# A change to a kernel

A Trainium2 kernel in raw Bass. Each change is traced through the code before it is run; then its result is given, and at the end why.

## The inputs

From the reference program:

~~~python
kernel_name = 'mk_prb_d1_jaxref_r4_4ffff2'
~~~

The reference program's inputs, by name, type and shape:

~~~text
L0_attn_x: float32 [16, 512, 256]
L0_attn_log_lambda: float32 [64]
L0_attn_B_w: float32 [64, 256]
L0_attn_C_w: float32 [256, 64]
L0_attn_D_skip: float32 [256]
L0_attn_ssm_norm_w: float32 [256]
L0_attn_ffn_norm_w: float32 [256]
L0_attn_w1: float32 [688, 256]
L0_attn_w2: float32 [256, 688]
L0_attn_w3: float32 [688, 256]
L0_ffn_gate_w: float32 [32, 256]
L0_ffn_gate_bias: float32 [32]
L0_ffn_w_gate: float32 [32, 128, 256]
L0_ffn_w_up: float32 [32, 128, 256]
L0_ffn_w_down: float32 [32, 256, 128]
L0_ffn_sh_gate: float32 [256, 256]
L0_ffn_sh_up: float32 [256, 256]
L0_ffn_sh_down: float32 [256, 256]
~~~

## The kernel

This version passes the check below. Parts that the changes do not touch are left out, as marked.

~~~python
from contextlib import ExitStack
import concourse.bass as bass
from concourse import mybir
P = 128
F32 = mybir.dt.float32
BF16 = mybir.dt.bfloat16
U32 = mybir.dt.uint32
ALU = mybir.AluOpType
ACT = mybir.ActivationFunctionType
AX_X = mybir.AxisListType.X
ds = bass.ds
D = 256
DC = D // P
N_STATE = 64
D_FF = 688
FT = -(-D_FF // P)
E = 32
NG = 8
# ... lines 19 to 22 left out
SHARED = 256
# ... lines 24 to 26 left out
ACCS = 4
ROW = D + 2
WEXP = 3 * D
GT = 4
G = GT * P
def is_(i, n):
    return isinstance(i, int) and i == n
class Steps:
    def __init__(self, eng, sem):
        self.eng, self.sem, self.base, self.n = eng, sem, 0, 0
    def done(self, ins):
        ins.then_inc(self.sem, 1)
        self.n += 1
    def wait(self):
        self.eng.wait_ge(self.sem, self.base + self.n)
    def enter(self, i, per):
        self.start = (self.base, self.n, per)
        self.base, self.n = self.base + self.n + i * per, 0
    def leave(self, count):
        base, n, per = self.start
        assert self.n == per, (self.n, per)
        self.base, self.n = base + n + count * per, 0
def build(nc, x, log_lambda, BT, CT, D_skip, ssm_w, ssm_w_col, ffn_w_col, w13T, w2T, gateT, gate_bias, wexp,
          shguT, shdT, out):
    T = x.shape[0]
    NT = T // P
    GROUPS = T // G
    NTILE = T * K // P + E
    NSLOT = NTILE * P
    PAIRS = NTILE // 2
    RING = 8
    CH = FT + SHARED // P
# ... lines 59 to 66 left out
    sorted_rows = nc.dram_tensor("sorted_rows", [NSLOT + P, ROW], F32).ap()
    accs = [nc.dram_tensor(f"acc{a}", [T + P, D], F32).ap() for a in range(ACCS)]
    tile_expert_dram = nc.dram_tensor("tile_expert_dram", [P * TE_C], U32).ap()
    with ExitStack() as ctx:
        def sb(name, shape, dt=F32):
            return ctx.enter_context(nc.sbuf_tensor(name, shape, dt))
        def sem(name):
            return ctx.enter_context(nc.semaphore(name))
        big = sb("big", [P, E * WEXP])
        xs = big[:, 0:NT * D].rearrange("p (t d) -> p t d", d=D)
# ... lines 77 to 80 left out
        w13 = sb("w13", [P, 2, DC, D_FF])
        w2 = sb("w2", [P, FT, D])
        shgu = sb("shgu", [P, 2, DC, SHARED])
        shd = sb("shd", [P, SHARED // P, D])
        bT = sb("bT", [P, DC, N_STATE])
        cT = sb("cT", [N_STATE, D])
        gT = sb("gT", [P, DC, E])
        skip_w = sb("skip_w", [P, D])
        ssmw_row = sb("ssmw_row", [P, D])
        ssmw_col = sb("ssmw_col", [P, DC])
        ffnw_col = sb("ffnw_col", [P, DC])
        bias_row = sb("bias_row", [P, E])
        loglam = sb("loglam", [N_STATE, 1])
        lam = sb("lam", [N_STATE, 1])
        ident = sb("ident", [P, P])
        before = sb("before", [P, P], BF16)
# ... lines 97 to 100 left out
        rms_eps = sb("rms_eps", [P, 1])
        stage = sb("stage", [P, K, ROW])
        stage_idx = sb("stage_idx", [P, K], U32)
        meta = sb("meta", [P, 3, K // 2, E])
        eq, eq_w, eq_s = (meta[:, j, :, :] for j in range(3))
        pad_row = sb("pad_row", [P, ROW])
        pad_starts = sb("pad_starts", [P, E], U32)
        bn6 = sb("bn6", [P, 2, GT, 6])
        mv4 = sb("mv4", [P, 2, GT, 2])
        mv = sb("mv", [P, NT, 2])
        rstd = sb("rstd", [P, NT])
        nmr = sb("nmr", [P, NT])
        rinv = sb("rinv", [P, NT])
# ... lines 114 to 117 left out
        arena = sb("arena", [P, 13824])
        at = [0]
        def take(n):
# ... lines 121 to 129 stand in the diff
        restart_et = sb("restart_et", [P, 512], BF16)
        work = stage[:, :, :].rearrange("p k w -> p (k w)")[:, 0:W]
        sel = sb("sel", [P, W])[:, :]
        logits, masked = tables[:, 0, :], tables[:, 0, :]
        scores = tables[:, 1, :]
# ... lines 135 to 141 left out
        gs_tg, rank_tg, beats_tg = (a.rearrange("p (t g) -> p t g", g=NG) for a in (gs, rank, beats))
        flat_meta = meta[:, :, :, :].rearrange("p a k e -> p (a k e)")
        ne, ntf, endt, base, nt_f, ones_e, full_f = (flat_meta[:, j * E:(j + 1) * E] for j in range(7))
        nt_u, full_u = nt_f.bitcast(U32), full_f.bitcast(U32)
        full = flat_meta[:, 7 * E:8 * E]
        den = flat_meta[:, 8 * E:8 * E + NT]
        te_cmp = sel[:, 0:TE_C * E].rearrange("p (c e) -> p c e", e=E)
        te_f = sel[:, TE_C * E:TE_C * E + TE_C]
        tile_i = sb("tile_i", [P, TE_C], U32)
# ... lines 151 to 179 stand in the diff
        dve_step = sem("dve_step")
# ... lines 181 to 194 stand in the diff
        padded = sem("padded")
        accs_zeroed = sem("accs_zeroed")
        ranks_used = sem("ranks_used")
        ranks_ready = sem("ranks_ready")
        routing_done = sem("routing_done")
        te_ready = sem("te_ready")
        te_stored = sem("te_stored")
        te_loaded = sem("te_loaded")
        lam_ready = sem("lam_ready")
        xn_ready = sem("xn_ready")
# ... lines 205 to 218 left out
        h_made = sem("h_made")
        down_ready = sem("down_ready")
        part_ready = sem("part_ready")
        part_stored = [sem(f"part_stored{j}") for j in range(2)]
# ... lines 223 to 237 left out
        ey_stored = [sem(f"ey_stored{j}") for j in range(RING)]
        f_loaded = [sem(f"f_loaded{j}") for j in range(4)]
# ... lines 240 to 246 stand in the diff
        LATE_HALVES = [7, 8, 9]
        def staged(g, halves):
            if isinstance(g, int) and not FIRST <= g <= LAST:
# ... lines 250 to 252 left out
        def apart(eng, *waits):
            values = [v if isinstance(v, int) else eng.to_reg(v) for _, v in waits]
            eng.wait_ge(consts_made, 1)
            for (s, _), v in zip(waits, values):
                eng.wait_ge(s, v)
        def groups(eng, body, step=None, per=0):
            for g in range(3):
                body(g, g % 2)
            with eng.Fori(0, (GROUPS - 6) // 2) as it:
                if step:
                    step.enter(it, per)
                for j in range(2):
                    body(2 * it + 3 + j, 1 - j)
                if step:
# ... lines 267 to 275 stand in the diff
                for j in range(4):
                    body(4 * it + j, j)
                if step:
                    step.leave(GROUPS // 4 - 2)
            for g in range(GROUPS - 4, GROUPS):
                body(g, g % 4)
        def first_apart(eng, count, body):
            body(0)
            with eng.Fori(1, count) as i:
                body(i)
        def pairs(eng, body):
            for n in range(1, RING):
                body(n, n)
            with eng.Fori(0, PAIRS // RING - 2) as it:
                for q in range(RING):
# ... lines 291 to 296 stand in the diff
                for j in range(4):
                    if not is_(it, 0):
                        sp.wait_ge(x_loaded[j], 16 * it)
# ... lines 300 to 320 stand in the diff
                sp.dma_start(tile_expert_dram.rearrange("(p c) -> p c", c=TE_C), te_u[:, :]).then_inc(te_stored, 16)
# ... lines 322 to 333 stand in the diff
                    lo = (LAST - FIRST) * BATCH * D
                    sp.dma_start(big[:, lo:], wexp[:, lo:]).then_inc(wexp_loaded, 16)
                elif not isinstance(g, int) or FIRST <= g < LAST:
                    sp.wait_ge(stage_x[1], BATCH * (g + (1 - FIRST)))
                    sp.dma_start(big[:, ds((g - FIRST) * BATCH * D, BATCH * D)],
                                 wexp[:, ds((g - FIRST) * BATCH * D, BATCH * D)]).then_inc(wexp_loaded, 16)
# ... lines 340 to 347 stand in the diff
                        sp.wait_ge(ey_stored[q], 32 * it)
                    sp.dma_start(rows[q], sorted_rows[ds((RING * it + q) * 2 * P, 2 * P), :]
                                 .rearrange("(s p) w -> p s w", p=P)).then_inc(rows_loaded[q], 16)
            first_apart(sp, PAIRS // RING, load_rows)
            for q in range(RING):
                sp.wait_ge(ey_stored[q], 32 * (PAIRS // RING))
            def load_sums(it):
                for q in range(4):
                    if not is_(it, 0):
                        sp.wait_ge(f_summed[q], it)
# ... lines 358 to 362 left out
        def _(pool):
            step = Steps(pool, pool_step)
# ... lines 365 to 376 left out
            step.wait()
            nc.gpsimd.affine_select(out=ident[:, :], in_=ident[:, :], compare_op=ALU.not_equal, fill=1.0, base=0,
                                    pattern=[[-1, P]], channel_multiplier=1)
            nc.gpsimd.affine_select(out=before[:, :], in_=before[:, :], compare_op=ALU.is_gt, fill=0.0, base=0,
                                    pattern=[[1, P]], channel_multiplier=-1)
            nc.gpsimd.memset(restart_te.rearrange("p (t e) -> p t e", e=E)[:, :, 0:1], 0.0)
# ... lines 383 to 388 stand in the diff
                    apart(pool, (stage_x[half], i + 1), (stage_meta[half], i + 1))
                    for k in range(K // 2 * half, K // 2 * (half + 1)):
                        pool.indirect_dma_start(
                            out=sorted_rows, out_offset=bass.IndirectOffsetOnAxis(ap=stage_idx[:, k:k + 1], axis=0),
                            in_=stage[:, k, :], in_offset=None).then_inc(scattered[half], 16)
            first_apart(pool, NT, scatter_tile)
            pool.wait_ge(accs_zeroed, 16 * (ACCS + (ACCS - 1) * GROUPS))
            pool.wait_ge(part_stored[0], 16 * GROUPS // 2)
            pool.wait_ge(part_stored[1], 16 * GROUPS // 2)
            def add_results(it):
                for q in range(RING):
                    waits = [(ey_act, RING * it + (q + 1)), (ey_dve, RING * it + (q + 1))]
                    if q >= 2:
                        waits.append((ey_stored[q - 2], 32 * it + 32))
                    elif not is_(it, 0):
                        waits.append((ey_stored[q + RING - 2], 32 * it))
                    apart(pool, *waits)
                    for s in range(2):
                        pool.indirect_dma_start(
                            out=accs[(2 * q + s) % ACCS],
                            out_offset=bass.IndirectOffsetOnAxis(ap=rows[q].bitcast(U32)[:, s, D:D + 1], axis=0),
                            in_=ey[q][:, s, :], in_offset=None, compute_op=ALU.add).then_inc(ey_stored[q], 16)
            first_apart(pool, PAIRS // RING, add_results)
# ... lines 412 to 460 stand in the diff
                    last = nc.scalar.activation(xT[:, c, :], ps[:, c, :], ACT.Copy)
                last.then_inc(xT_ready, 1)
            def rms_z(n):
# ... lines 464 to 467 left out
                step.wait()
# ... lines 469 to 475 left out
            def gate_tile(g, s):
                act.wait_ge(gu_ready, CH * g + s + 1)
                if not is_(g, 0) or s >= 2:
                    act.wait_ge(h_made, CH * g + s - 1)
                m = f_rows(s)
                nc.scalar.activation(gate[s % 2][0:m, :], ps[0:m, 2 + 2 * (s % 2), :], ACT.Silu
                                     ).then_inc(gate_ready, 1)
            def stage_half(i, half):
                if is_(i, 0):
                    act.wait_ge(routing_done, 1)
                else:
                    apart(act, (scattered[half], 16 * (K // 2) * i))
                nc.scalar.activation(stage[:, K // 2 * half:K // 2 * (half + 1), 0:D],
                                     xs[:, ds(i, 1), :].to_broadcast([P, K // 2, D]), ACT.Identity,
                                     bias=nmr[:, ds(i, 1)], scale=rstd[:, ds(i, 1)]).then_inc(stage_x[half], 1)
# ... lines 491 to 504 stand in the diff
                for i, half in staged(g, LATE_HALVES):
                    stage_half(i, half)
# ... lines 507 to 512 stand in the diff
            def rT_copy(n, par):
                act.wait_ge(rposed, n + 1)
                nc.scalar.activation(rT[par], ps[:, par, :], ACT.Copy).then_inc(rT_ready, 1)
            def e_gate(n, par):
# ... lines 517 to 534 left out
            with act.Fori(0, FN // 4) as it:
                for q in range(4):
                    act.wait_ge(f_summed[q], it + 1)
# ... lines 538 to 542 left out
        def _(dve):
            step = Steps(dve, dve_step)
            tt, tsc = nc.vector.tensor_tensor, nc.vector.tensor_scalar
            def do(ins):
                step.done(ins)
                step.wait()
            def a0_stats(g, j):
                dve.wait_ge(x_loaded[j], 16 * (g // 4 + 1) if isinstance(g, int) else 4 * (g - j) + 16)
                for t in range(GT):
                    last = nc.vector.bn_stats(bn6[:, j % 2, t, :], xs[:, ds(g * GT + t, 1), :]
                                              .rearrange("p t d -> p (t d)"))
                step.done(last)
                apart(dve, (dve_step, step.base + step.n))
                for t in range(GT):
# ... lines 557 to 588 stand in the diff
                v = [sc.rearrange("p (n j) -> p n j", j=EG)[:, :, j] for j in range(EG)]
                tt(hi01, v[0], v[1], ALU.max)
# ... lines 591 to 609 stand in the diff
                      beats.unsqueeze(2).to_broadcast([P, NT * NG, EG]), ALU.mult))
            def r_top8(s):
                for j in range(2 * GT):
                    last = nc.vector.max(max8[:, s % 2, j, :], masked_te[:, 2 * GT * s + j, :])
                do(last)
                for j in range(2 * GT):
                    t = 2 * GT * s + j
                    last = nc.vector.match_replace(repl_te[:, t, :], max8[:, s % 2, j, :], masked_te[:, t, :], -1e30)
                step.done(last)
            def r_select():
                step.wait()
                tt(sel, repl, masked, ALU.not_equal).then_inc(sel_ready, 1)
            def r_order():
                dve.wait_ge(sel_ready, 1)
                do(nc.vector.tensor_tensor_scan(work, restart_te, sel, 0.0, ALU.mult, ALU.add))
                do(nc.vector.scalar_tensor_tensor(order_te, sel_te, -101.0, work_te, ALU.mult, ALU.add))
            def r_slots(b):
                r = slice(512 * b, 512 * (b + 1))
                dve.wait_ge(ranks_ready, b + 1)
                do(nc.vector.tensor_tensor_scan(work[:, r], restart_et[:, :], ps[:, 6, :], 0.0, ALU.mult, ALU.add))
                do(nc.vector.tensor_copy(ne[:, b * 512 // NT:(b + 1) * 512 // NT],
                                         work[:, r].rearrange("p (e t) -> p e t", t=NT)[:, :, NT - 1]))
                do(tt(work[:, r], work[:, r], ps[:, 6, :], ALU.subtract))
                tt(work[:, r], work[:, r], ps[:, 7, :], ALU.add).then_inc(ranks_used, 1)
            def r_bases():
# ... lines 635 to 638 left out
                do(tsc(full_u, full_u, P.bit_length() - 1, None, ALU.logical_shift_right))
                nc.vector.memset(ones_e, 1.0)
                nc.vector.tensor_copy(full, full_u)
                do(nc.vector.tensor_copy(ntf, nt_u))
                do(nc.vector.tensor_tensor_scan(endt, ones_e, ntf, 0.0, ALU.mult, ALU.add))
                do(tt(base, endt, ntf, ALU.subtract))
                do(tt(full, full, base, ALU.add))
                tsc(base, base, float(P), None, ALU.mult)
                tsc(pad_starts[:, :], full, float(P), None, ALU.mult).then_inc(starts_ready, 1)
            def r_slot_table():
                do(tt(slot_te.rearrange("p t e -> p e t"), work.rearrange("p (e t) -> p e t", t=NT),
                      base.unsqueeze(2).to_broadcast([P, E, NT]), ALU.add))
            def r_weights():
                do(tt(weight_te, scores_te, sel_te, ALU.mult))
            def r_weight_sums():
                do(nc.vector.tensor_reduce(den, weight_te, AX_X, ALU.add))
                do(tsc(den, den, 1e-20, None, ALU.add))
                do(nc.vector.reciprocal(den, den))
                do(tsc(den, den, ROUTE_SCALE, None, ALU.mult))
            def r_weight_table():
                do(tt(weight_te, weight_te, den.unsqueeze(2).to_broadcast([P, NT, E]), ALU.mult))
            def r_tile_experts():
# ... lines 661 to 663 left out
                do(nc.vector.tensor_reduce(te_f, te_cmp, AX_X, ALU.add))
                do(tsc(te_f, te_f, float(E - 1), float(WEXP), ALU.min, ALU.mult))
                do(nc.vector.tensor_copy(te_u[:, :], te_f))
                dve.sem_inc(te_ready, 1)
# ... lines 668 to 699 stand in the diff
                   rinv[:, ds(n * GT, GT)].unsqueeze(2).to_broadcast([P, GT, N_STATE]), ALU.mult
                   ).then_inc(bu_scaled, 1)
# ... lines 702 to 705 left out
            def make_x1(n, par):
# ... lines 707 to 717 left out
                dve.wait_ge(part_stored[par], 8 * (n - par))
# ... lines 719 to 725 left out
            def h_tile(g, s):
                m = f_rows(s)
                dve.wait_ge(gate_ready, CH * g + s + 1)
                tt(h[0:m, s, :], gate[s % 2][0:m, :], ps[0:m, 3 + 2 * (s % 2), :], ALU.mult).then_inc(h_made, 1)
            def stage_meta_half(i, half):
# ... lines 731 to 734 left out
                else:
                    dve.wait_ge(scattered[half], 16 * (K // 2) * i)
# ... lines 737 to 742 left out
                with nc.allow_low_precision(reason="one term of each sum isn't zero, an integer below 2**24"):
                    nc.vector.tensor_reduce(stage_idx[:, ks], eq_s, AX_X, ALU.add
                                            ).then_inc(stage_meta[half], 1)
            def finish_part(g, par):
                dve.wait_ge(down_ready, g + 1)
                for b in range(2):
                    last = tt(part[par][:, 2 * b:2 * b + 2, :], part[par][:, 2 * b:2 * b + 2, :],
                              ps[:, 6 + b, :].rearrange("p (t d) -> p t d", d=D), ALU.add)
                last.then_inc(part_ready, 1)
            def dve_group(g, par):
                more = not is_(g, GROUPS - 1)
# ... lines 754 to 760 stand in the diff
                    if more and s == 2:
                        bu_scale(g + 1)
                    if more and s == 3:
                        scan(g + 1)
                    if more and s == 4:
                        make_x1(g + 1, 1 - par)
                if more:
                    make_z(g + 1)
                route_late(g)
# ... lines 770 to 783 stand in the diff
                dve.wait_ge(eg_ready, n + 1)
                tt(eh[par], eg[par], ps[:, 2 + par, :].rearrange("p (s u i) -> p s u i", s=2, u=2)[:, :, 1, :],
                   ALU.mult).then_inc(eh_ready, 1)
# ... lines 787 to 790 left out
            def ehT_copy(n, par):
                dve.wait_ge(ehposed, n + 1)
                nc.vector.tensor_copy(ehT[par], ps[:, 4 + par, 0:2 * P]).then_inc(ehT_ready, 1)
# ... lines 794 to 801 left out
            def sum_accs(it):
                for q in range(4):
                    y = f_in[q]
                    dve.wait_ge(f_loaded[q], 16 * ACCS * (it + 1))
                    tt(y[0], y[0], y[1], ALU.add)
                    do(tt(y[2], y[2], y[3], ALU.add))
                    if not is_(it, 0):
                        dve.wait_ge(f_stored[q], 16 * it)
                    tt(f_out[q], y[0], y[2], ALU.add).then_inc(f_summed[q], 1)
            sum_accs(0)
            with dve.Fori(1, FN // 4) as it:
                step.enter(it - 1, 4)
                sum_accs(it)
                step.leave(FN // 4 - 1)
        @block.tensor
# ... lines 817 to 823 stand in the diff
                                  ident[:, :])
# ... lines 825 to 843 stand in the diff
                    pe.wait_ge(part_ready, 1)
                else:
                    pe.wait_ge(ranks_used, b)
                mm(ps[:, 6, :], ones_bf[:, :], sel_et[:, 512 * b:512 * (b + 1)], start=True, stop=True)
                mm(ps[:, 7, :], before[:, :], sel_et[:, 512 * b:512 * (b + 1)], start=True, stop=True
                   ).then_inc(ranks_ready, 1)
# ... lines 850 to 873 left out
            def gu_product(g, s):
                if not is_(g, 0) or s >= 2:
                    pe.wait_ge(h_made, CH * g + s - 1)
                m = f_rows(s)
                src = xT if s < 2 else zT
                w = shgu if s < 2 else w13
                lo = P * (s if s < 2 else s - 2)
                for u in range(2):
                    for c in range(DC):
                        last = mm(ps[0:m, 2 + 2 * (s % 2) + u, :], w[:, u, c, lo:lo + m], src[:, c, :],
                                  start=c == 0, stop=c == DC - 1)
                last.then_inc(gu_ready, 1)
            def down_product(g):
                pe.wait_ge(h_made, CH * (g + 1) - 1)
                if not is_(g, 0):
                    pe.wait_ge(part_ready, g)
                for t in range(GT):
                    for s in range(CH):
                        m = f_rows(s)
                        if t == 0 and s == CH - 1:
                            pe.wait_ge(h_made, CH * (g + 1))
                        w = shd[:, s, :] if s < 2 else w2[0:m, s - 2, :]
                        last = mm(ps[:, 6 + t // 2, (t % 2) * D:(t % 2 + 1) * D], h[0:m, s, t * P:(t + 1) * P], w,
                                  start=s == 0, stop=s == CH - 1)
                last.then_inc(down_ready, 1)
# ... lines 899 to 907 stand in the diff
                        transpose_group(g + 1, xn, xn_ready, xposed)
                    if more and s == 2:
# ... lines 910 to 912 left out
                    if more and s == 4:
                        y_product(g + 1)
# ... lines 915 to 926 stand in the diff
                pe.wait_ge(rows_loaded[q], 16 // RING * (n - q) + 16)
                for s in range(2):
                    for c in range(DC):
# ... lines 930 to 1010 left out
~~~

## The check

Each version is built for the chip and then run in the instruction-level simulator with its race detector on. The run must end, and the outputs must be finite and agree with the reference within bounds. A version can fail by a data race, a semaphore race, a deadlock, NaN or inf, wrong values, a read of memory that it has not written, or a refusal by the build. The simulator fills memory that was never written with NaN and refuses most reads of bytes that still belong to an earlier tile.

## Change 1, to the kernel above

~~~diff
--- before.py
+++ after.py
@@ -121,9 +121,25 @@
             at[0] += n
             assert at[0] <= 13824
             return arena[:, at[0] - n:at[0]]
+        xn = take(GT * D).rearrange("p (t d) -> p t d", d=D)
+        xT = take(DC * G).rearrange("p (c n) -> p c n", c=DC)
+        bu = take(GT * N_STATE).rearrange("p (t n) -> p t n", n=N_STATE)
+        hs = take(G)[0:N_STATE, :]
+        lam_b = take(G)[0:N_STATE, :]
+        x1 = take(GT * D).rearrange("p (t d) -> p t d", d=D)
+        z = take(GT * D).rearrange("p (t d) -> p t d", d=D)
+        at_zT = at[0]
+        zT = take(DC * G).rearrange("p (c n) -> p c n", c=DC)
+        at_h = at[0]
+        h = take(CH * G).rearrange("p (f n) -> p f n", n=G)
+        gate = [take(G) for _ in range(2)]
+        at_part = at[0]
+        part = [take(GT * D).rearrange("p (t d) -> p t d", d=D) for _ in range(2)]
+        at[0] = at_h
         a0_xn = [take(GT * D).rearrange("p (t d) -> p t d", d=D) for _ in range(2)]
         a0_xT = [take(DC * G).rearrange("p (c n) -> p c n", c=DC) for _ in range(2)]
-        a0_sq = [take(GT * D).rearrange("p (t d) -> p t d", d=D) for _ in range(2)]
+        a0_lT = [take(G)[0:E, :] for _ in range(2)]
+        assert at[0] <= at_part
         spare = big[:, NT * D + 3 * W:]
         sel_et = spare[:, 0:W // 2].bitcast(BF16)
         restart_te = spare[:, W // 2:W].bitcast(BF16)
@@ -151,29 +167,23 @@
         tile_f = sb("tile_f", [P, TE_C])
         max8 = sb("max8", [P, 2, GT * 2, K])
         at[0] = 0
-        xn = take(GT * D).rearrange("p (t d) -> p t d", d=D)
-        xT = take(DC * G).rearrange("p (c n) -> p c n", c=DC)
-        zT = take(DC * G).rearrange("p (c n) -> p c n", c=DC)
-        bu = take(GT * N_STATE).rearrange("p (t n) -> p t n", n=N_STATE)
-        hs = take(G)[0:N_STATE, :]
-        lam_b = take(G)[0:N_STATE, :]
-        x1 = take(GT * D).rearrange("p (t d) -> p t d", d=D)
-        z = take(GT * D).rearrange("p (t d) -> p t d", d=D)
-        part = [take(GT * D).rearrange("p (t d) -> p t d", d=D) for _ in range(2)]
-        h = take(CH * G).rearrange("p (f n) -> p f n", n=G)
-        gate = [take(G) for _ in range(2)]
-        at[0] = 0
         rows = [take(2 * ROW).rearrange("p (s w) -> p s w", w=ROW) for _ in range(RING)]
         rT = [take(2 * D) for _ in range(2)]
+        assert at[0] <= at_zT
+        at[0] = at_zT
         eg = [take(2 * INNER).rearrange("p (s i) -> p s i", i=INNER) for _ in range(2)]
         eh = [take(2 * INNER).rearrange("p (s i) -> p s i", i=INNER) for _ in range(2)]
+        assert at[0] <= at_h
+        at[0] = at_h
         ehT = [take(2 * P) for _ in range(2)]
         ey = [take(2 * D).rearrange("p (s d) -> p s d", d=D) for _ in range(RING)]
+        assert at[0] <= at_part
         at[0] = 0
         f_in = [[big[:, (ACCS * q + a) * FW:(ACCS * q + a + 1) * FW] for a in range(ACCS)] for q in range(4)]
         f_out = [take(FW) for _ in range(4)]
         ps = ctx.enter_context(nc.psum_tensor("ps", [P, 8, 512], F32))
         x_loaded = [sem(f"x_loaded{j}") for j in range(4)]
+        router_loaded = sem("router_loaded")
         consts_loaded = sem("consts_loaded")
         consts_made = sem("consts_made")
         pool_step = sem("pool_step")
@@ -181,14 +191,20 @@
         act_step = sem("act_step")
         var_ready = sem("var_ready")
         std_ready = sem("std_ready")
-        a0_xn_ready = sem("a0_xn_ready")
-        a0_xn_free = sem("a0_xn_free")
+        nmr_ready = sem("nmr_ready")
+        a0_xn_dve = sem("a0_xn_dve")
+        a0_xn_act = sem("a0_xn_act")
         a0_xposed = sem("a0_xposed")
         a0_xT_ready = sem("a0_xT_ready")
+        a0_products_ready = sem("a0_products_ready")
+        a0_lT_ready = sem("a0_lT_ready")
         a0_logits_ready = sem("a0_logits_ready")
+        logits_kept = sem("logits_kept")
+        ms_x_ready = sem("ms_x_ready")
         scores_ready = sem("scores_ready")
         rms_x_ready = sem("rms_x_ready")
-        weights_folded = sem("weights_folded")
+        bT_folded = sem("bT_folded")
+        w13_folded = sem("w13_folded")
         sel_ready = sem("sel_ready")
         sel_et_ready = sem("sel_et_ready")
         starts_ready = sem("starts_ready")
@@ -240,7 +256,7 @@
         f_summed = [sem(f"f_summed{j}") for j in range(4)]
         f_stored = [sem(f"f_stored{j}") for j in range(4)]
         block = ctx.enter_context(nc.Block())
-        CONSTS = 14
+        CONSTS = 13
         def f_rows(s):
             return P if s < CH - 1 else D_FF - (FT - 1) * P
         HALVES = {0: [0], 1: [1], 3: [2], 4: [3], 5: [4], 6: [5], 7: [6]}
@@ -267,9 +283,12 @@
                     step.leave((GROUPS - 6) // 2)
             for g in range(GROUPS - 3, GROUPS):
                 body(g, g % 2)
-        def quads(eng, body, step=None, per=0):
-            for g in range(4):
-                body(g, g)
+        LEAD = 3
+        def exists(g):
+            return not isinstance(g, int) or 0 <= g < GROUPS
+        def a0_groups(eng, body, step=None, per=0):
+            for g in range(-LEAD, 4):
+                body(g, g % 4)
             with eng.Fori(1, GROUPS // 4 - 1) as it:
                 if step:
                     step.enter(it - 1, per)
@@ -291,6 +310,12 @@
                     body(RING * it + RING + q, q)
             for q in range(RING):
                 body(PAIRS - RING + q, q)
+        def store_padding(eng, half):
+            eng.wait_ge(starts_ready, 1)
+            eng.wait_ge(padded, 16)
+            with eng.Fori(0, E // 2) as e:
+                start = eng.value_load(pad_starts[0:1, ds(e + half * (E // 2), 1)], min_val=0, max_val=NSLOT)
+                eng.dma_start(sorted_rows[ds(start, P), :], pad_row[:, :]).then_inc(padded, 16)
         @block.sync
         def _(sp):
             def load_x(it):
@@ -300,21 +325,29 @@
                     sp.dma_start(xs[:, ds((4 * it + j) * GT, GT), :],
                                  x[ds((4 * it + j) * G, G), :].rearrange("(t p) d -> p t d", p=P)
                                  ).then_inc(x_loaded[j], 16)
-            first_apart(sp, GROUPS // 4, load_x)
+            load_x(0)
+            for dst, src in ((bT[:, :, :], BT), (ssmw_col[:, :], ssm_w_col),
+                             (skip_w[:, :], D_skip.partition_broadcast(P)),
+                             (ssmw_row[:, :], ssm_w.partition_broadcast(P)),
+                             (loglam[:, :], log_lambda.rearrange("(n a) -> n a", a=1)),
+                             (bias_row[:, :], gate_bias.partition_broadcast(P)),
+                             (cT[:, :], CT), (ffnw_col[:, :], ffn_w_col),
+                             (shgu[:, :, :, :], shguT), (w13[:, :, :, :], w13T),
+                             (w2[:, 0:FT - 1, :], w2T[0:(FT - 1) * P, :].rearrange("(f p) d -> p f d", p=P)),
+                             (w2[0:D_FF - (FT - 1) * P, FT - 1, :], w2T[(FT - 1) * P:, :]),
+                             (shd[:, :, :], shdT)):
+                sp.dma_start(dst, src).then_inc(consts_loaded, 16)
+            with sp.Fori(1, GROUPS // 4) as it:
+                load_x(it)
             sp.wait_ge(consts_made, 1)
             sp.dma_start(sorted_rows[T * K:NSLOT, :].rearrange("(t p) w -> p t w", p=P),
                          pad_row[:, :].unsqueeze(1).to_broadcast([P, E, ROW])).then_inc(padded, 16)
             for acc in accs:
                 sp.dma_start(acc[T:, :], pad_row[:, 0:D]).then_inc(accs_zeroed, 16)
-            def store_padding():
-                sp.wait_ge(starts_ready, 1)
-                sp.wait_ge(padded, 16)
-                with sp.Fori(0, E) as e:
-                    start = sp.value_load(pad_starts[0:1, ds(e, 1)], min_val=0, max_val=NSLOT)
-                    sp.dma_start(sorted_rows[ds(start, P), :], pad_row[:, :]).then_inc(padded, 16)
             def zero_accs(g):
-                for acc in accs[1:]:
-                    sp.dma_start(acc[ds(g * G, G), :].rearrange("(t p) d -> p t d", p=P),
+                for a in range(1, ACCS):
+                    sp.wait_ge(h_made, CH * g + 2 * a)
+                    sp.dma_start(accs[a][ds(g * G, G), :].rearrange("(t p) d -> p t d", p=P),
                                  pad_row[:, 0:D].unsqueeze(1).to_broadcast([P, GT, D])).then_inc(accs_zeroed, 16)
             def turn_tile_experts():
                 sp.wait_ge(te_ready, 1)
@@ -322,12 +355,13 @@
                 sp.wait_ge(te_stored, 16)
                 sp.dma_start(te_row[:, :], tile_expert_dram.rearrange("(a n) -> a n", a=1)).then_inc(te_loaded, 16)
             def store_part(g, par):
+                zero_accs(g)
+                if is_(g, 1):
+                    store_padding(sp, 0)
                 sp.wait_ge(part_ready, g + 1)
                 sp.dma_start(accs[0][ds(g * G, G), :].rearrange("(t p) d -> p t d", p=P), part[par]
                              ).then_inc(part_stored[par], 16)
-                zero_accs(g)
-                if is_(g, 0):
-                    store_padding()
+                if is_(g, 1):
                     turn_tile_experts()
                 if is_(g, LAST):
                     sp.wait_ge(stage_x[1], NT)
@@ -340,8 +374,7 @@
             groups(sp, store_part)
             sp.wait_ge(scattered[0], 16 * (K // 2) * NT)
             sp.wait_ge(scattered[1], 16 * (K // 2) * NT)
-            sp.wait_ge(part_stored[0], 16 * GROUPS // 2)
-            sp.wait_ge(part_stored[1], 16 * GROUPS // 2)
+            sp.wait_ge(h_made, CH * GROUPS)
             def load_rows(it):
                 for q in range(RING):
                     if not is_(it, 0):
@@ -383,6 +416,7 @@
             nc.gpsimd.memset(restart_et[:, :].rearrange("p (e t) -> p e t", t=NT)[:, :, 0:1], 0.0)
             nc.gpsimd.iota(pad_row[:, D:D + 1].bitcast(U32), pattern=[[0, 1]], base=T, channel_multiplier=1
                            ).then_inc(consts_made, 1)
+            store_padding(pool, 1)
             pool.wait_ge(padded, 16 * (E + 1))
             def scatter_tile(i):
                 for half in range(2):
@@ -412,49 +446,46 @@
         @block.scalar
         def _(act):
             step = Steps(act, act_step)
-            for dst, src in ((gT[:, :, :], gateT), (bias_row[:, :], gate_bias.partition_broadcast(P)),
-                             (bT[:, :, :], BT), (cT[:, :], CT), (skip_w[:, :], D_skip.partition_broadcast(P)),
-                             (ssmw_row[:, :], ssm_w.partition_broadcast(P)), (ssmw_col[:, :], ssm_w_col),
-                             (ffnw_col[:, :], ffn_w_col), (loglam[:, :], log_lambda.rearrange("(n a) -> n a", a=1)),
-                             (w13[:, :, :, :], w13T),
-                             (w2[:, 0:FT - 1, :], w2T[0:(FT - 1) * P, :].rearrange("(f p) d -> p f d", p=P)),
-                             (w2[0:D_FF - (FT - 1) * P, FT - 1, :], w2T[(FT - 1) * P:, :]),
-                             (shgu[:, :, :, :], shguT), (shd[:, :, :], shdT)):
-                act.dma_start(dst, src).then_inc(consts_loaded, 16)
+            act.dma_start(gT[:, :, :], gateT).then_inc(router_loaded, 16)
             act.wait_ge(consts_made, 1)
             def a0_std(g):
                 act.wait_ge(var_ready, g + 1)
                 nc.scalar.activation(rstd[:, ds(g * GT, GT)], mv[:, ds(g * GT, GT), 1], ACT.Sqrt, bias=ln_eps[:, :]
                                      ).then_inc(std_ready, 1)
+            def a0_normalise(g, par):
+                apart(act, (nmr_ready, g + 1))
+                for t in range(GT // 2, GT):
+                    i = g * GT + t
+                    last = nc.scalar.activation(a0_xn[par][:, t, :], xs[:, ds(i, 1), :].rearrange("p t d -> p (t d)"),
+                                                ACT.Identity, bias=nmr[:, ds(i, 1)], scale=rstd[:, ds(i, 1)])
+                last.then_inc(a0_xn_act, 1)
             def a0_copy(g, par):
                 act.wait_ge(a0_xposed, g + 1)
                 for c in range(DC):
                     last = nc.scalar.activation(a0_xT[par][:, c, :], ps[:, 2 * par + c, :], ACT.Copy)
                 last.then_inc(a0_xT_ready, 1)
-                for t in range(GT):
-                    last = nc.scalar.activation(a0_sq[par][:, t, :], a0_xn[par][:, t, :], ACT.Square,
-                                                accum_out=rinv[:, ds(g * GT + t, 1)])
-                last.then_inc(a0_xn_free, 1)
-            def a0_evacuate(g, par):
+            def a0_copy_products(g, par):
+                act.wait_ge(a0_products_ready, g + 1)
+                nc.scalar.activation(a0_lT[par], ps[0:E, 4 + par, :], ACT.Copy).then_inc(a0_lT_ready, 1)
+            def a0_keep_logits(g, par):
                 act.wait_ge(a0_logits_ready, g + 1)
-                nc.scalar.activation(logits[:, ds(g * GT * E, GT * E)], ps[:, 4 + par, 0:GT * E], ACT.Copy
-                                     ).then_inc(act_step, 1)
+                nc.scalar.activation(logits[:, ds(g * GT * E, GT * E)], ps[:, 6 + par, 0:GT * E], ACT.Copy
+                                     ).then_inc(logits_kept, 1)
             def act_a0(g, j):
-                if not is_(g, GROUPS - 1):
-                    a0_std(g + 1)
-                a0_copy(g, j % 2)
-                if not is_(g, 0):
-                    a0_evacuate(g - 1, (j + 1) % 2)
-            a0_std(0)
-            quads(act, act_a0)
-            a0_evacuate(GROUPS - 1, 1)
-            step.n += GROUPS
-            step.wait()
-            act.wait_ge(consts_loaded, 16 * CONSTS)
-            nc.scalar.activation(rinv[:, :], rinv[:, :], ACT.Sqrt, bias=rms_eps[:, :], scale=1.0 / D
-                                 ).then_inc(rms_x_ready, 1)
-            nc.scalar.activation(scores, logits, ACT.Sigmoid).then_inc(scores_ready, 1)
-            nc.scalar.activation(lam[:, :], loglam[:, :], ACT.Sigmoid).then_inc(lam_ready, 1)
+                if exists(g + 1):
+                    a0_copy(g + 1, (j + 1) % 2)
+                if exists(g + 3):
+                    a0_std(g + 3)
+                if exists(g):
+                    a0_copy_products(g, j % 2)
+                if exists(g + 2):
+                    a0_normalise(g + 2, j % 2)
+                if exists(g - 1):
+                    a0_keep_logits(g - 1, (j + 1) % 2)
+            a0_groups(act, act_a0)
+            act.wait_ge(ms_x_ready, 1)
+            nc.scalar.activation(rinv[:, :], rinv[:, :], ACT.Sqrt, bias=rms_eps[:, :]).then_inc(rms_x_ready, 1)
+            a0_keep_logits(GROUPS - 1, 1)
             def xT_copy(n):
                 act.wait_ge(xposed, n + 1)
                 for c in range(DC):
@@ -491,14 +522,15 @@
             def act_group(g, par):
                 more = not is_(g, GROUPS - 1)
                 for s in range(CH):
-                    gate_tile(g, s)
+                    if not is_(g, 0) or s >= 2:
+                        gate_tile(g, s)
                     if more and s == CH - 1:
                         rms_z(g + 1)
                     if more and s == 1:
                         xT_copy(g + 1)
                     for i, half in staged(g, HALVES.get(s, [])):
                         stage_half(i, half)
-                    if is_(g, 0) and s == CH - 1:
+                    if is_(g, 1) and s == 0:
                         act.wait_ge(sel_ready, 1)
                         nc.scalar.activation(sel_et.rearrange("p (e t) -> p t e", t=NT), sel_te, ACT.Copy
                                              ).then_inc(sel_et_ready, 1)
@@ -507,6 +539,12 @@
                 if more:
                     zT_copy(g + 1)
             xT_copy(0)
+            act.wait_ge(consts_loaded, 16 * CONSTS)
+            nc.scalar.activation(lam[:, :], loglam[:, :], ACT.Sigmoid).then_inc(lam_ready, 1)
+            act.wait_ge(logits_kept, GROUPS)
+            nc.scalar.activation(scores, logits, ACT.Sigmoid).then_inc(scores_ready, 1)
+            gate_tile(0, 0)
+            gate_tile(0, 1)
             rms_z(0)
             zT_copy(0)
             groups(act, act_group, step, 2)
@@ -557,32 +595,29 @@
                     last = nc.vector.bn_aggr(mv4[:, j % 2, t, :], bn6[:, j % 2, t, :])
                 do(last)
                 nc.vector.tensor_copy(mv[:, ds(g * GT, GT), :], mv4[:, j % 2, :, :]).then_inc(var_ready, 1)
-            def normalise(dst, g):
-                for t in range(GT):
+            def normalise(dst, g, tiles):
+                for t in range(tiles):
                     i = g * GT + t
                     last = tsc(dst[:, t, :], xs[:, ds(i, 1), :].rearrange("p t d -> p (t d)"),
                                rstd[:, ds(i, 1)], nmr[:, ds(i, 1)], ALU.mult, ALU.add)
                 return last
-            def dve_a0(g, j):
-                if not is_(g, GROUPS - 1):
-                    a0_stats(g + 1, (j + 1) % 4)
+            def a0_normalise(g, par):
                 of_g = ds(g * GT, GT)
                 dve.wait_ge(std_ready, g + 1)
                 do(nc.vector.reciprocal(rstd[:, of_g], rstd[:, of_g]))
                 do(nc.vector.scalar_tensor_tensor(nmr[:, of_g], mv[:, of_g, 0], -1.0, rstd[:, of_g],
                                                   ALU.mult, ALU.mult))
+                dve.sem_inc(nmr_ready, 1)
                 if not isinstance(g, int) or g >= 2:
-                    dve.wait_ge(a0_xn_free, g - 1)
-                normalise(a0_xn[j % 2], g).then_inc(a0_xn_ready, 1)
-            a0_stats(0, 0)
-            quads(dve, dve_a0, step, 16)
-            dve.wait_ge(consts_loaded, 16 * CONSTS)
-            for c in range(DC):
-                tsc(bT[:, c, :], bT[:, c, :], ssmw_col[:, c:c + 1], None, ALU.mult)
-                for m in range(2):
-                    tsc(w13[:, m, c, :], w13[:, m, c, :], ffnw_col[:, c:c + 1], None, ALU.mult)
-            tt(skip_w[:, :], skip_w[:, :], ssmw_row[:, :], ALU.mult).then_inc(weights_folded, 1)
-            def r_groups():
+                    dve.wait_ge(a0_xposed, g - 1)
+                normalise(a0_xn[par], g, GT // 2).then_inc(a0_xn_dve, 1)
+            def dve_a0(g, j):
+                if exists(g + 3):
+                    a0_stats(g + 3, (j + 3) % 4)
+                if exists(g + 2):
+                    a0_normalise(g + 2, j % 2)
+            a0_groups(dve, dve_a0, step, 16)
+            def r_pairs():
                 dve.wait_ge(scores_ready, 1)
                 do(tt(sc.rearrange("p (t e) -> p t e", e=E), scores_te,
                       bias_row[:, :].unsqueeze(1).to_broadcast([P, NT, E]), ALU.add))
@@ -591,19 +626,19 @@
                 tt(lo01, v[0], v[1], ALU.min)
                 tt(hi23, v[2], v[3], ALU.max)
                 do(tt(lo23, v[2], v[3], ALU.min))
+            def r_groups():
                 tt(gs, hi01, hi23, ALU.max)
                 do(tt(lo01, lo01, lo23, ALU.max))
                 do(tt(hi01, hi01, hi23, ALU.min))
                 do(tt(hi01, hi01, lo01, ALU.max))
                 do(tt(gs, gs, hi01, ALU.add))
-            def r_ranks():
                 for g in range(NG):
                     last = nc.vector.memset(rank_tg[:, :, g:g + 1], float(NG - 1 - g))
                 do(last)
-                for s in range(1, NG):
-                    do(tt(beats_tg[:, :, 0:NG - s], gs_tg[:, :, 0:NG - s], gs_tg[:, :, s:NG], ALU.is_ge))
-                    do(tt(rank_tg[:, :, s:NG], rank_tg[:, :, s:NG], beats_tg[:, :, 0:NG - s], ALU.add))
-                    do(tt(rank_tg[:, :, 0:NG - s], rank_tg[:, :, 0:NG - s], beats_tg[:, :, 0:NG - s], ALU.subtract))
+            def r_ranks(s):
+                do(tt(beats_tg[:, :, 0:NG - s], gs_tg[:, :, 0:NG - s], gs_tg[:, :, s:NG], ALU.is_ge))
+                do(tt(rank_tg[:, :, s:NG], rank_tg[:, :, s:NG], beats_tg[:, :, 0:NG - s], ALU.add))
+                do(tt(rank_tg[:, :, 0:NG - s], rank_tg[:, :, 0:NG - s], beats_tg[:, :, 0:NG - s], ALU.subtract))
             def r_mask():
                 do(tsc(beats, rank, float(TOP_GROUPS), None, ALU.is_lt))
                 do(tt(masked.rearrange("p (n j) -> p n j", j=EG), sc.rearrange("p (n j) -> p n j", j=EG),
@@ -668,32 +703,34 @@
                 dve.sem_inc(routing_done, 1)
             def route(g, s):
                 if is_(g, 0):
-                    r_top8(s)
+                    if s == 0:
+                        r_groups()
+                    elif s < CH - 1:
+                        r_ranks(s)
+                    else:
+                        r_ranks(s)
+                        r_mask()
                 elif is_(g, 1):
-                    if s < 4:
-                        r_slots(s)
-                    elif s == 4:
+                    if s == 1:
+                        r_order()
+                    elif 2 <= s < 6:
+                        r_slots(s - 2)
+                    elif s == 6:
                         r_bases()
-                    elif s == 5:
+                    elif s == 7:
                         r_slot_table()
-                    elif s == 6:
-                        r_weights()
-                    elif s == 7:
-                        r_weight_sums()
             def route_late(g):
                 if is_(g, 0):
+                    for s in range(NT // (2 * GT)):
+                        r_top8(s)
                     r_select()
-                    r_order()
                 elif is_(g, 1):
+                    r_weights()
+                    r_weight_sums()
                     r_weight_table()
                     r_tile_experts()
-            dve.wait_ge(lam_ready, 1)
-            do(nc.vector.memset(lam_b, 1.0))
-            tsc(lam_b, lam_b, lam[:, :], None, ALU.mult)
-            dve.wait_ge(rms_x_ready, 1)
-            do(nc.vector.reciprocal(rinv[:, :], rinv[:, :]))
             def a1_norm(n):
-                normalise(xn, n).then_inc(xn_ready, 1)
+                normalise(xn, n, GT).then_inc(xn_ready, 1)
             def bu_scale(n):
                 dve.wait_ge(bu_ready, n + 1)
                 tt(bu, ps[:, 0, 0:GT * N_STATE].rearrange("p (t n) -> p t n", n=N_STATE),
@@ -754,7 +791,8 @@
                 if more:
                     a1_norm(g + 1)
                 for s in range(CH):
-                    h_tile(g, s)
+                    if not is_(g, 0) or s >= 2:
+                        h_tile(g, s)
                     route(g, s)
                     for i, half in staged(g, HALVES.get(s, [])):
                         stage_meta_half(i, half)
@@ -770,14 +808,29 @@
                 for i, half in staged(g, LATE_HALVES):
                     stage_meta_half(i, half)
                 finish_part(g, par)
-            dve.wait_ge(a0_xn_free, GROUPS)
             a1_norm(0)
-            r_groups()
+            do(tt(rinv[:, :], mv[:, :, 1], rstd[:, :], ALU.mult))
+            tt(rinv[:, :], rinv[:, :], rstd[:, :], ALU.mult).then_inc(ms_x_ready, 1)
+            dve.wait_ge(consts_loaded, 16 * CONSTS)
+            for c in range(DC):
+                last = tsc(bT[:, c, :], bT[:, c, :], ssmw_col[:, c:c + 1], None, ALU.mult)
+            last.then_inc(bT_folded, 1)
+            nc.vector.memset(lam_b, 1.0)
+            do(tt(skip_w[:, :], skip_w[:, :], ssmw_row[:, :], ALU.mult))
+            dve.wait_ge(rms_x_ready, 1)
+            do(nc.vector.reciprocal(rinv[:, :], rinv[:, :]))
             bu_scale(0)
+            dve.wait_ge(lam_ready, 1)
+            do(tsc(lam_b, lam_b, lam[:, :], None, ALU.mult))
             scan(0)
-            r_ranks()
+            for c in range(DC):
+                for m in range(2):
+                    last = tsc(w13[:, m, c, :], w13[:, m, c, :], ffnw_col[:, c:c + 1], None, ALU.mult)
+            last.then_inc(w13_folded, 1)
             make_x1(0, 0)
-            r_mask()
+            h_tile(0, 0)
+            h_tile(0, 1)
+            r_pairs()
             make_z(0)
             groups(dve, dve_group, step, 2 * (4 * BATCH + 3))
             def e_hidden(n, par):
@@ -817,7 +870,8 @@
         def _(pe):
             mm, tp = nc.tensor.matmul, nc.tensor.transpose
             def a0_transpose(g, par):
-                pe.wait_ge(a0_xn_ready, g + 1)
+                pe.wait_ge(a0_xn_dve, g + 1)
+                pe.wait_ge(a0_xn_act, g + 1)
                 for c in range(DC):
                     for t in range(GT):
                         last = tp(ps[:, 2 * par + c, t * P:(t + 1) * P], a0_xn[par][:, t, c * P:(c + 1) * P],
@@ -825,19 +879,25 @@
                 last.then_inc(a0_xposed, 1)
             def a0_router(g, par):
                 pe.wait_ge(a0_xT_ready, g + 1)
+                for c in range(DC):
+                    last = mm(ps[0:E, 4 + par, :], gT[:, c, :], a0_xT[par][:, c, :], start=c == 0, stop=c == DC - 1)
+                last.then_inc(a0_products_ready, 1)
+            def a0_logits(g, par):
+                apart(pe, (a0_lT_ready, g + 1))
                 for t in range(GT):
-                    for c in range(DC):
-                        last = mm(ps[:, 4 + par, t * E:(t + 1) * E], a0_xT[par][:, c, t * P:(t + 1) * P],
-                                  gT[:, c, :], start=c == 0, stop=c == DC - 1)
+                    last = tp(ps[:, 6 + par, t * E:(t + 1) * E], a0_lT[par][:, t * P:(t + 1) * P], ident[0:E, 0:E])
                 last.then_inc(a0_logits_ready, 1)
             pe.wait_ge(consts_made, 1)
-            pe.wait_ge(consts_loaded, 16 * CONSTS)
+            pe.wait_ge(router_loaded, 16)
             def pe_a0(g, j):
-                if not is_(g, GROUPS - 1):
+                if exists(g + 1):
                     a0_transpose(g + 1, (j + 1) % 2)
-                a0_router(g, j % 2)
-            a0_transpose(0, 0)
-            quads(pe, pe_a0)
+                if exists(g):
+                    a0_router(g, j % 2)
+                if exists(g - 1):
+                    a0_logits(g - 1, (j + 1) % 2)
+            a0_groups(pe, pe_a0)
+            a0_logits(GROUPS - 1, 1)
             def rank_product(b):
                 if b == 0:
                     pe.wait_ge(sel_et_ready, 1)
@@ -899,9 +959,10 @@
             def pe_group(g, par):
                 more = not is_(g, GROUPS - 1)
                 for s in range(CH):
-                    gu_product(g, s)
-                    if is_(g, 1) and s < 4:
-                        rank_product(s)
+                    if not is_(g, 0) or s >= 2:
+                        gu_product(g, s)
+                    if is_(g, 1) and 2 <= s < 6:
+                        rank_product(s - 2)
                     if s == 1:
                         pe.wait_ge(zT_ready, g + 1)
                     if more and s == 1:
@@ -915,12 +976,15 @@
                 down_product(g)
                 if more:
                     transpose_group(g + 1, z, z_ready, zposed)
-            pe.wait_ge(weights_folded, 1)
-            pe.wait_ge(scores_ready, 1)
             transpose_group(0, xn, xn_ready, xposed)
+            pe.wait_ge(bT_folded, 1)
+            pe.wait_ge(consts_loaded, 16 * CONSTS)
             bu_product(0)
+            gu_product(0, 0)
             bu_transpose(0)
+            gu_product(0, 1)
             y_product(0)
+            pe.wait_ge(w13_folded, 1)
             transpose_group(0, z, z_ready, zposed)
             groups(pe, pe_group)
             def r_transpose(n, q):
~~~

### Trace

1. The hunks, in order.
 - Arena: group buffers are laid out first, the `a0_*` buffers move onto `h`/`gate`, `a0_sq` becomes `a0_lT`, and the expert buffers are split into three spans.
 - Semaphores: `router_loaded`, `nmr_ready`, `a0_xn_dve/act`, `a0_products_ready`, `a0_lT_ready`, `logits_kept`, `ms_x_ready`, `bT_folded` and `w13_folded` are new. `CONSTS` goes from 14 to 13.
 - `quads` becomes `a0_groups` with a lead of 3.
 - SP: constants move here, padding is shared with Pool, `zero_accs` is paced by `h_made`, and the `part_stored` waits before `load_rows` go.
 - ACT and DVE: normalisation is shared, the mean square comes from the variance, and routing steps are re-timed.
 - PE: the router product is transposed (banks 4-5, then 6-7), and `gu_product(0,0)` and `(0,1)` move into the prologue.

2. Arena, with GT*D = 1024, G = 512 and CH = 8 (FT = 6). `xn` 0, `xT` 1024, `bu` 2048, `hs` 2304, `lam_b` 2816, `x1` 3328, `z` 4352, `zT` 5376, `h` 6400, `gate` 10496, `part` 11520 to 13568, under 13824. `a0_xn` is 6400-8448, `a0_xT` ends at 10496 and `a0_lT` at 11520, which meets `assert at[0] <= at_part` exactly. Rows: 8*2*258 = 4128, plus `rT` 1024, gives 5152 <= 5376. WEXP = 768 fits INNER = 128 (512 + 256), so `eg`+`eh` end at 6400, equal to `at_h`. `ehT`+`ey` end at 11008. The asserts hold; the definition of INNER is left out.

3. Trip counts of `a0_groups`. Body -3 has j = 1: `a0_stats(0, 0)` and `a0_std(0)`. Body -2 has j = 2: stats 1, then normalise 0 with par 0. Body -1: stats 2, normalise 1, transpose 0 and copy 0. In the loop, j = 1 calls `a0_stats(4*it+4, 0)`, which waits 4*(4it+4)+16 = 16(it+2), right for the next load on slot 0. DVE steps are two for stats and two for normalise, so 4*4 = 16 matches `per`. The last four bodies drop absent groups through `exists`.

4. Is `a0_xn[par]` overwritten by ACT while PE still transposes group g? `nmr_ready` is incremented before DVE waits for `a0_xposed`, so it gives no such cover. ACT's own body does: `a0_copy(g+1)` waits `a0_xposed` >= g+2 before `a0_normalise(g+2)`. DVE's half waits `a0_xposed, g-1`, for group 2 a value of 1, meaning transpose 0 is done.

5. The other double buffers. `a0_copy(g+1)` overwrites the `a0_xT` of g-1. It waits on transpose g+1, which follows `a0_router(g-1)` on PE, and the Trainium skill's TensorE text says matmuls complete in program order. `a0_copy_products(g)` overwrites the `a0_lT` of g-2; it waits on router g, issued after `a0_logits(g-2)`. For PSUM, transpose g+1 reuses the banks that copy g-1 read. PE waits `a0_xn_act` >= g+2, made in ACT body g-1, after copy g-1 in body g-2. Router g waits for copy g, later on ACT than `a0_copy_products(g-2)`. Logits g-1 wait for products g-1, later than `a0_keep_logits(g-3)`. No bank has two owners here.

6. New operands. `mm(ps[0:E, 4 + par, :], gT[:, c, :], a0_xT...)` has K = 128, M = 32, N = 512 fp32, one bank. The transpose takes [32,128] with `ident[0:E, 0:E]` to [128,32]. Four of them write disjoint columns and nothing accumulates. All are legal, and the logits keep their token layout.

7. Mean square: the old code summed squares of normalised x. The new `mv[:,:,1]*rstd*rstd` is var/(var+eps), equal because the normalised mean is zero. The 1/D scale is rightly dropped from the Sqrt. `rinv` goes DVE, `ms_x_ready`, ACT, `rms_x_ready`, DVE reciprocal, `bu_scale(0)`.

8. Constants: bT, ssmw_col, skip_w, ssmw_row, loglam, bias_row, cT, ffnw_col, shgu, w13, two w2 parts and shd make 13. PE waits all 13 before `bu_product(0)`; DVE and ACT wait before their first reads. `gT` has `router_loaded`. The removed `weights_folded` is replaced by `bT_folded` before `bu_product` and `w13_folded` before the first `w13` product.

9. Does the prologue deadlock? DVE writes `xn`; PE transposes; ACT `xT_copy(0)`; PE `bu_product`, then gu(0,0). DVE `bu_scale` needs `bu_ready` and `rms_x_ready`, both earlier. PE `bu_transpose`, gu(0,1). ACT makes lam, scores and gates 0 and 1, then `rms_z(0)`. DVE scan, `make_x1`, `h_tile(0,0..1)`, `r_pairs`, `make_z`. Each wait points to an already reachable instruction. The bodies of `bu_product`, `scan` and `make_x1` are left out. `gu_ready` and `h_made` reach 2; the loops skip s < 2 in group 0, so gu(0,2) waits `h_made` >= 1 correctly.

10. First writes to `h` and `gate` over a0 bytes: `gate[0]` waits `gu_ready`, after every `a0_logits` on PE. `h_tile` waits `gate_ready`, later than all ACT uses of those bytes. Dropping the `a0_xn_free` wait before `a1_norm(0)` is harmless because `xn` no longer overlaps `a0_xn`.

11. Routing. Group 0: `r_groups`, ranks 1 to 7, mask; late: eight `r_top8`, select. `max8` halves are reused after the intervening `do`, which waits on the earlier match_replace. Group 1: ACT waits `sel_ready` after gate (1,0), which DVE increments after `make_z(1)` without further help from ACT. `rank_product(0)` at s = 2 waits `sel_et_ready` and `part_ready` 1; `r_slots(0..3)` run at s = 2..5. `down_product(1)` waits `h_made` 15, the h tile at s = 6, after the last read of banks 6-7. Bases need all four and come at s = 6. Weights in `route_late` still precede `r_tile_experts`, which overwrites `sel`. Where `sc`, `gs` and `rank` live is left out.

12. Padding: can SP's `padded` >= 16 be met by Pool's increments? Pool adds only after its own wait for 16, which only the first DMA can supply. The final 16*(E+1) counts 1+16+16 DMAs. Can the halves hit the same rows? Starts coincide only if one expert has a count that is a multiple of 128 and the next has fewer than 128. With 32 experts that needs an odd draw; it is a small residual risk. Pool's read of `pad_row` is ordered through SP's `consts_made` wait.

13. SP pacing: part 0 is stored before the `starts_ready` wait in group 1, so `make_x1(2)` gets `part_stored[0]` = 16 and DVE reaches `r_bases`. `accs_zeroed` still totals 4+3*16 DMAs for 16 groups. No circle.

14. `load_rows` without `part_stored`: rows cover 0-4128, whose last readers precede `h_made` = CH*GROUPS. `part` from 11520 is outside all expert buffers, and `ehT`/`ey` over `h` depend on PE work after `down_product`. Pool still waits both `part_stored` before adding to `accs`.

15. Weighing: no fault follows from the printed lines. The riskiest new access is ACT's half of `a0_xn`, closed by `act.wait_ge(a0_xposed, g + 1)` inside the preceding `a0_copy`. Unseen aliases and the shared `padded` semaphore leave some doubt. The forecast is a pass.

Verdict before the run: it passes the check (chance of passing: 82 in 100).

### Result

The version failed with a data race.

~~~text
RaceCondition: Single-core race (core 0)
READ(meta) without proper synchronization with prior op WRITE(meta) which is DVE instruction #488, but this READ is only synchronized with DVE instructions through #487.
Prior Instruction I-3068 : DVE TensorScalarPtr wait:S[dve_step]>=142 out=[dt.float32@meta_set+96:[[384, 128], [1, 32]]] in=[dt.float32@meta_set+96:[[384, 128], [1, 32]], 128] op0=AluOpType.mult reverse0=False op1=AluOpType.bypass reverse1=False apply_transpose=False is_tensor_scalar_addr=False is_scalar_tensor_tensor=False is_tensor_tensor_scan=False negate_second_output=False 
Current Instruction I-3072 : DVE TensorTensor out=[dt.float32@big_set+20480:[[24576, 128], [1, 32], [32, 64]]] in=[dt.float32@stage_set:[[2064, 128], [1, 2048]], dt.float32@meta_set+96:[[384, 128], [1, 32], [0, 64]]] op=AluOpType.add  update:S[dve_step]++1
~~~

## Trying a fix

The message names two DVE instructions: I-3068, #488, scales the 32 words of `meta` at offset 96, and I-3072 reads them broadcast over 64 tiles, synchronised only through #487. Offset 96 is `base`, fourth of the 32-word slices. The writer is `tsc(base, base, float(P), None, ALU.mult)` in `r_bases`, which increments nothing; the `pad_starts` write after it raises only `starts_ready`. The reader is `r_slot_table`. Before, `r_bases` ran at s = 4, where `make_x1` followed, likely with a step wait. The line `elif s == 6:` puts it one slice before the table, with only `h_tile(1, 7)` between, which waits for ACT. A repair must wait for the scaling's completion; stepping the write does so wherever the slices stand. The other printed routing steps have such a wait.

~~~diff
--- before.py
+++ after.py
@@ -679,5 +679,5 @@
                 do(tt(base, endt, ntf, ALU.subtract))
                 do(tt(full, full, base, ALU.add))
-                tsc(base, base, float(P), None, ALU.mult)
+                do(tsc(base, base, float(P), None, ALU.mult))
                 tsc(pad_starts[:, :], full, float(P), None, ALU.mult).then_inc(starts_ready, 1)
             def r_slot_table():
~~~

The scaling now raises `dve_step`, and DVE waits for it before `pad_starts` and the slot table. The extra step falls in group 1, unrolled outside the `Fori` loops, so no `leave` assertion counts it and later waits carry the larger `step.n`. No other engine has to act for the wait. The main risk is a second fault that this race hid: the shared `padded` count, the earlier `load_rows`, or aliases in left-out lines. A pass is likelier than not. Chance of passing: 85 in 100.

The patched version stopped with an error in the simulator.

~~~text
RuntimeError: Attempt to update semaphore #129 padded in software dma but it must start at 0 and instead its value is 32
~~~

### A second try, on top of the first

The run stops without the race on `meta`, so that fault no longer shows and another, hidden behind it, does. The message says that a software DMA updates `padded` while it holds 32 and that the semaphore must start at 0. `store_padding(pool, 1)` issues from Pool, a software queue, and its copies raise `padded`. Its own wait needs 16 from SP's fill, and 32 means that another SP copy has been counted as well. Sharing the loop between SP and Pool set this off. The Trainium skill's DMA page asks for a dedicated semaphore that is 0 at its first DMA use. Pool's copies need their own count; the last wait must then take 17 SP copies on `padded` and 16 Pool copies on the new one. The other printed Pool copies raise `scattered` and `ey_stored`, which no other printed engine raises.

~~~diff
--- before.py
+++ after.py
@@ -210,4 +210,5 @@
         starts_ready = sem("starts_ready")
         padded = sem("padded")
+        pool_padded = sem("pool_padded")
         accs_zeroed = sem("accs_zeroed")
         ranks_used = sem("ranks_used")
@@ -311,10 +312,10 @@
             for q in range(RING):
                 body(PAIRS - RING + q, q)
-        def store_padding(eng, half):
+        def store_padding(eng, half, stored):
             eng.wait_ge(starts_ready, 1)
             eng.wait_ge(padded, 16)
             with eng.Fori(0, E // 2) as e:
                 start = eng.value_load(pad_starts[0:1, ds(e + half * (E // 2), 1)], min_val=0, max_val=NSLOT)
-                eng.dma_start(sorted_rows[ds(start, P), :], pad_row[:, :]).then_inc(padded, 16)
+                eng.dma_start(sorted_rows[ds(start, P), :], pad_row[:, :]).then_inc(stored, 16)
         @block.sync
         def _(sp):
@@ -358,5 +359,5 @@
                 zero_accs(g)
                 if is_(g, 1):
-                    store_padding(sp, 0)
+                    store_padding(sp, 0, padded)
                 sp.wait_ge(part_ready, g + 1)
                 sp.dma_start(accs[0][ds(g * G, G), :].rearrange("(t p) d -> p t d", p=P), part[par]
@@ -417,6 +418,7 @@
             nc.gpsimd.iota(pad_row[:, D:D + 1].bitcast(U32), pattern=[[0, 1]], base=T, channel_multiplier=1
                            ).then_inc(consts_made, 1)
-            store_padding(pool, 1)
-            pool.wait_ge(padded, 16 * (E + 1))
+            store_padding(pool, 1, pool_padded)
+            pool.wait_ge(padded, 16 * (E // 2 + 1))
+            pool.wait_ge(pool_padded, 16 * (E // 2))
             def scatter_tile(i):
                 for half in range(2):
~~~

`pool_padded` is 0 when Pool first uses it and only Pool's 16 copies raise it, to 256. SP's fill and 16 copies bring `padded` to 272, and Pool waits for both before it scatters. The start wait for 16 still orders both halves after the fill. Risks are one semaphore more in the total, padding rows shared across the two halves, and faults in the scatter and expert phases, which this stop may have hidden. A pass remains likely. Chance of passing: 80 in 100.

The patched version passed the check.

The last run confirms both patches together on the check; the patched version was not run on a chip. The run with the first patch alone had already stopped without the `meta` message. Both faults are cured. `do` waits before the `pad_starts` write, which reads only `full`, so that overlap is given up; `step.done` there with a `step.wait` in `r_slot_table` would also order the pair. The shared padding stays. The role of `make_x1` was a guess at left-out lines. The last write of `r_slots` raises only `ranks_used` and has no wait of its own either; the waits inside `r_bases` cover it before `r_slot_table` reads `work`.

## Why change 1 failed

The deciding rule is that program order on VectorE does not synchronise a read with an earlier write. It comes from the message and from the Trainium skill's VectorE text. Before the change, a step wait in `make_x1(g + 1, 1 - par)` likely covered the multiply; its body is partly left out. The skill's text also measures one intervening DVE op as enough to remove the stale read, and two stand here: the `pad_starts` write and `h_tile(1, 7)`. So probably only the checker objects; this pair was not run on a chip.

The second rule is that a semaphore raised by a software DMA must be 0 at the first such use, as the second message and the skill's DMA page say. It holds even where the waits on the count are sound. Before the change SP alone raised `padded`, and Pool only waited on it.

The trace in hindsight. Step 11 missed the first fault. It says "`r_slots(0..3)` run at s = 2..5" and "Bases need all four and come at s = 6", testing cross-engine readiness and banks 6-7 but never the DVE-to-DVE edge from `r_bases` to `r_slot_table`. It assumed that routing steps could move freely along `s`.

At `s` = 6 and 7 the printed `scan` and `make_x1` calls, tied to 3 and 4, do not fall between the two steps. Step 15's "no fault follows from the printed lines" is therefore false.

Step 12 asked the wrong question of `padded`. It tested whether a wait could be met by the other engine's increments, which it rightly excluded, and whether the total was right. It did not ask whether Pool's first software DMA finds the semaphore at 0. The printed lines answer that: Pool issues only after its wait for 16 on the semaphore that it then raises.

Its condition for coinciding padding starts is also too broad: across the two halves, only experts on opposite sides of the split matter.

To carry over. When steps on one engine's queue are moved to other places in its program, list each write issued without its own increment and wait, and check that a completion wait covering it still stands before its next reader. When DMAs are moved to Pool's queue, check that the semaphore they raise is still 0 at their first use.
